# A change to a kernel

A Trainium2 kernel in raw Bass. Each change is traced through the code before it is run; then its result is given, and at the end why.

## The inputs

The reference program's inputs, by name, type and shape:

~~~text
x: float32 [1250, 512]
src: int32 [21250]
dst: int32 [21250]
edge_attr_128: float32 [21250, 128]
edge_attr_64: float32 [21250, 64]
L0_gnn_W_e: float32 [64, 512]
L0_gnn_b_e: float32 [512]
L0_gnn_W1: float32 [512, 1024]
L0_gnn_b1: float32 [1024]
L0_gnn_g1: float32 [1024]
L0_gnn_beta1: float32 [1024]
L0_gnn_W2: float32 [1024, 512]
L0_gnn_b2: float32 [512]
L0_gnn_g2: float32 [512]
L0_gnn_beta2: float32 [512]
L0_gnn_eps: float32 []
L1_gnn_W1: float32 [512, 640]
L1_gnn_b1: float32 [512]
L1_gnn_W2: float32 [512, 512]
L1_gnn_b2: float32 [512]
L1_gnn_W_ih: float32 [1536, 512]
L1_gnn_W_hh: float32 [1536, 512]
L1_gnn_b_ih: float32 [1536]
L1_gnn_b_hh: float32 [1536]
L1_gnn_gamma: float32 [512]
L1_gnn_beta: float32 [512]
L1_gnn_run_mean: float32 [512]
L1_gnn_run_var: float32 [512]
~~~

## The kernel

This version passes the check below. Parts that the changes do not touch are left out, as marked.

~~~python
from contextlib import ExitStack
import concourse.bass as bass
from concourse import mybir
F32 = mybir.dt.float32
F32R = mybir.dt.float32r
I32 = mybir.dt.int32
ALU = mybir.AluOpType
ACT = mybir.ActivationFunctionType
P = 128
N, E, D = 1250, 21250, 512
ED0, ED1 = 64, 128
H0 = 2 * D
EPS = 1e-5
KD = D // P
KH = H0 // P
# ... lines 16 to 18 left out
CHUNK = 4
CHUNKS = -(-TILES // CHUNK)
STEPS = -(-TILES // 2)
BLOCKS = -(-N // P)
RAW, ADD_BANKS, PLACE_BANKS, MSG, HOT, RING = 14, 2, 3, 6, 3, 3
SUM_LAG = 2
TURN_X = 3
BE_HI, BE_LO, WITH_BE = 64, 96, 97
COPY_AFTER, TURN_AFTER, ADD_AFTER = 0, 1, 1
FIN = 4
# ... lines 29 to 34 stand in the diff
                  ("run_mean", KD), ("run_var", KD), ("eps", 1)):
    COLS[_name] = (sum(w for _, w in COLS.values()), _k)
NCOLS = sum(w for _, w in COLS.values())
KB = 1024
def rows_in(block):
    return min(P, N - block * P)
def blocks_of(q):
    at, w = NODE_CHUNKS[q]
    return range(at // P, -(-(at + w) // P))
def gnn_program(nc, x, src, dst, attr0, attr1, W_e, b_e, W1, W2, V1h, V1e, v_b1, V2, v_b2, Wg, cols, out):
    with ExitStack() as ctx:
# ... lines 46 to 50 left out
        def sem(name):
# ... lines 52 to 66 left out
        ident = keep("ident", P)
# ... lines 68 to 71 left out
        moments = keep("moments", 2 * 4)
        minus_half = keep("minus_half", KD)
        one_eps = keep("one_eps", 1)
        gate_bias = keep("gate_bias", 2 * KD)
        bn_scale = keep("bn_scale", KD)
# ... lines 77 to 85 left out
        def vec(name, k=0):
            return col[:, COLS[name][0] + k:COLS[name][0] + k + 1]
# ... lines 88 to 125 left out
        y_t = at("y_t", [P, KD, N], F32, B0)
        rows = at("rows", [P, BLOCKS, D], F32, A0)
        V1h_raw = at("V1h_raw", [P, KD, D], F32, A0 + 20 * KB)
        V1h_hi = at("V1h_hi", [P, KD, D], F32R, B0 + 20 * KB)
        V1h_lo = at("V1h_lo", [P, KD, D], F32R, B0 + 28 * KB)
        x1_hi = at("x1_hi", [P, KD, N], F32R, B0 + 40 * KB)
        x1_lo = at("x1_lo", [P, KD, N], F32R, B0 + 60 * KB)
        table_sb = at("table_sb", [P, 2, D], F32, A0 + 56 * KB)
        vb1_bc = at("vb1_bc", [P, D], F32, B0 + 36 * KB)
        lnx = at("lnx", [P, 2, D], F32, B0 + 96 * KB)
# ... lines 136 to 153 left out
        g_z = at("g_z", [P, 2, 512], F32, B0 + 4 * KB)
        g_n = at("g_n", [P, 512], F32, B0 + 112 * KB)
        g_d = at("g_d", [P, 512], F32, B0 + 114 * KB)
        bn_t = at("bn_t", [P, KD, N], F32, B0 + 92 * KB)
# ... lines 158 to 160 left out
        assert B0 + 128 * KB + 4 * N <= nc.sbuf_usable_end
        table_dram = nc.dram_tensor("table_dram", [N, D], F32).ap()
        tables = [x, table_dram]
        banks = psum("banks", [P, 8, 512])
        bank = [banks[:, b, :] for b in range(8)]
        sum_bank = bank[4:6]
        add_bank, place_bank = bank[2:4], [bank[0], bank[1], bank[6]]
        degree_bank = bank[7]
        start_bank = bank[7]
        h_n_bank = [bank[7], bank[4], bank[3]]
        last_bank = [bank[b] for b in (5, 4, 6, 7, 0, 1, 2, 3, 0, 1)]
        misc = bank[7]
        lf_bank = bank[0]
        src_in, dst_in, we_in, cols_in, w1_in, w2_in = map(
            sem, ("src_in", "dst_in", "we_in", "cols_in", "w1_in", "w2_in"))
        x_in_done = [sem(f"x_in_done{q}") for q in range(XQ)]
        pool_consts, dst_ready, base_ready, base_copied = map(sem, ("pool_consts", "dst_ready", "base_ready", "base_copied"))
        left_ready, left_counted, flag_ready = map(sem, ("left_ready", "left_counted", "flag_ready"))
        eps_ready, x_turned, agg_start, agg_zero = map(sem, ("eps_ready", "x_turned", "agg_start", "agg_zero"))
        we_split, w1_split, w2_split = map(sem, ("we_split", "w1_split", "w2_split"))
        agg_done, agg_high, agg_low = ([sem(f"{n}{L}") for L in range(2)] for n in ("agg_done", "agg_high", "agg_low"))
        mlp_mm, mlp_out, silu_done, s_split = map(sem, ("mlp_mm", "mlp_out", "silu_done", "s_split"))
        var_ready, rstd_ready, bn_ready = map(sem, ("var_ready", "rstd_ready", "bn_ready"))
        rows_in_done, v1h_in, v1e_in, vb2_in, v2_in, wg_in = map(
            sem, ("rows_in_done", "v1h_in", "v1e_in", "vb2_in", "v2_in", "wg_in"))
        v1h_split, v1e_split, vb2_split, v2_split, wg_split = map(
            sem, ("v1h_split", "v1e_split", "vb2_split", "v2_split", "wg_split"))
        wh_in, wh_split, wn_split, h_n_mm, h_n_out = map(sem, ("wh_in", "wh_split", "wn_split", "h_n_mm", "h_n_out"))
        degree_added = sem("degree_added")
        back_turned, back_added, x1_ready, x1_turned, x1_high, x1_low = map(
            sem, ("back_turned", "back_added", "x1_ready", "x1_turned", "x1_high", "x1_low"))
        table_mm, table_ready = map(sem, ("table_mm", "table_ready"))
        table_out = [sem(f"table_out{i}") for i in range(2)]
        m_mm, m_high, m_low = map(sem, ("m_mm", "m_high", "m_low"))
        gate_mm, r_done, z_done, n_in, n_done, gru_done = map(
            sem, ("gate_mm", "r_done", "z_done", "n_in", "n_done", "gru_done"))
        fin_turned, fin_bias, fin_ready = map(sem, ("fin_turned", "fin_bias", "fin_ready"))
        fin_out = [sem(f"fin_out{i}") for i in range(FIN)]
        gate_bias_ready = sem("gate_bias_ready")
        dve_step = sem("dve_step")
        (add_mm, added, relued, low, hot_ready, summed, window_copied, window_turned, window_added,
         attr_high, attr_split) = ([sem(f"{n}{L}") for L in range(2)] for n in (
             "add_mm", "added", "relued", "low", "hot_ready", "summed", "window_copied", "window_turned",
             "window_added", "attr_high", "attr_split"))
        placed, primed = ([sem(f"{n}{L}") for L in range(2)] for n in ("placed", "primed"))
        gathered = [sem(f"gathered{i}") for i in range(RAW)]
        attr_in = [[sem(f"attr_in{L}_{i}") for i in range(RING)] for L in range(2)]
        lf_free, lf_idx_ready, lf_gathered, lf_attr_in, lf_mm, lf_msg_steps, lf_hot_ready, lf_summed, lf_copied, lf_turned, lf_added = (
            [sem(f"{n}{L}") for L in range(2)] for n in (
# ... lines 210 to 213 left out
        def wait(engine, semaphore, value):
            if not isinstance(value, int) or value > 0:
                engine.wait_ge(semaphore, value)
# ... lines 217 to 221 left out
        def rows_of(L, t):
            slot = t % RAW
            return raw[L][slot * 2 // RAW][:, slot % (RAW // 2), :]
# ... lines 225 to 229 left out
            return range(2 * j, min(TILES, 2 * j + 2))
        def edge_bank(t):
            i = t // 2
            return place_bank[i % PLACE_BANKS] if odd(t) else add_bank[i % ADD_BANKS]
        def last_step(g):
            return (min(TILES, (g + 1) * GROUP) - 1) // 2
        def chunk_tiles(c):
# ... lines 237 to 242 stand in the diff
        @block.sync
        def _(sp):
            def load_chunk(L, c):
                parts = attr_parts[L]
                wait(sp, attr_split[L], c - RING + 1)
                sp.dma_start(attr[L][0:parts, c % RING, :], attr_dram[L][:, c * CHUNK * P:(c + 1) * CHUNK * P]
                             ).then_inc(attr_in[L][c % RING], 16)
            def load_leftover_attr(L):
                sp.wait_ge(flag_ready, 1)
                left = sp.value_load(left_value, min_val=0, max_val=1)
                with sp.If(left > 0):
                    with sp.Fori(0, TILES) as t:
                        sp.wait_ge(lf_free[L], t + 1)
                        sp.dma_start(attr[L][0:attr_parts[L], 0, 0:P],
                                     attr_dram[L][:, bass.ds(t * P, P)]).then_inc(lf_attr_in[L], 16)
                    sp.wait_ge(agg_done[L], 1)
            by_block = x.rearrange("(t p) d -> p t d", p=P)
            sp.dma_start(src_sb[:, :], src[:, 0:TILES]).then_inc(src_in, 16)
            for c in range(RING):
                load_chunk(0, c)
            sp.wait_ge(add_mm[0], 1)
            for c in range(RING, CHUNKS):
                load_chunk(0, c)
                q = c - RING
                if q < XQ:
                    sp.dma_start(x_in[:, q * XB:(q + 1) * XB, :], by_block[:, q * XB:(q + 1) * XB, :]).then_inc(x_in_done[q], 16)
                k = c - 3 * RING
                if 0 <= k < KD:
                    sp.dma_start(W1_raw[:, k, :], W1[k * P:(k + 1) * P, :]).then_inc(w1_in, 16)
            load_leftover_attr(0)
            sp.wait_ge(agg_start, BLOCKS)
            sp.wait_ge(add_mm[0], TILES)
            sp.dma_start(W2_raw[:, :, :], W2.rearrange("(k p) n -> p k n", p=P)).then_inc(w2_in, 16)
            sp.wait_ge(mlp_mm, KH * 3)
            sp.dma_start(V1h_raw[:, :, :], V1h.rearrange("(k p) n -> p k n", p=P)).then_inc(v1h_in, 16)
            sp.dma_start(rows[:, :, :], by_block).then_inc(rows_in_done, 16)
            sp.dma_start(V1e_sb[:, :], V1e).then_inc(v1e_in, 16)
            sp.dma_start(vb1_bc[:, :], v_b1.partition_broadcast(P)).then_inc(rows_in_done, 16)
# ... lines 281 to 287 stand in the diff
                             ).then_inc(table_out[b % 2], 16)
                if b == BLOCKS // 2:
                    sp.wait_ge(back_turned, BLOCKS)
                    sp.wait_ge(v1h_split, 1)
                    for c in range(RING):
                        load_chunk(1, c)
            for c in range(RING, CHUNKS):
                load_chunk(1, c)
                if c == 3 * RING:
                    for i in range(2):
                        sp.wait_ge(table_out[i], 16 * (BLOCKS // 2))
                k = c - 3 * RING
                if 0 <= k < KD:
                    sp.dma_start(V2_raw[:, k, :], V2[k * P:(k + 1) * P, :]).then_inc(v2_in, 16)
            load_leftover_attr(1)
            sp.wait_ge(agg_done[1], 1)
            for m in range(KD):
                if m:
                    sp.wait_ge(wg_split, m)
                part = slice(0, (1 if m == 0 else 2) * KD * 3 * P)
                sp.dma_start(Wg_raw[:, part], Wg[m][:, part]).then_inc(wg_in, 16)
            for b in range(BLOCKS):
                sp.wait_ge(fin_ready, b + 1)
                sp.dma_start(out[b * P:b * P + rows_in(b), :], fin[0:rows_in(b), b % FIN, :]
                             ).then_inc(fin_out[b % FIN], 16)
            for i in range(FIN):
                sp.wait_ge(fin_out[i], 16 * len(range(i, BLOCKS, FIN)))
        @block.gpsimd
        def _(pool):
# ... lines 317 to 320 left out
            def wait_table(L):
                if L == 0:
                    pool.wait_ge(src_in, 16)
                else:
                    for i in range(2):
                        pool.wait_ge(table_out[i], 16 * (BLOCKS // 2))
# ... lines 327 to 358 left out
            nc.gpsimd.memset(ident[:, :], 0.0).then_inc(pool_consts, 1)
# ... lines 360 to 386 left out
        def _(pe):
            def product(acc, terms, start=True, stop=True):
                passes = [(a, b) for a_hi, a_lo, b_hi, b_lo in terms for a, b in ((a_hi, b_hi), (a_hi, b_lo), (a_lo, b_hi))]
                for i, (a, b) in enumerate(passes):
                    mm = nc.tensor.matmul(acc, a, b, start=start and i == 0,
                                          stop=stop and i == len(passes) - 1)
                return mm
            def keep_busy(turns):
                for _ in range(turns):
                    nc.tensor.transpose(bank[3][:, 0:P], ident[:, :], ident[:, :])
            def edge_product(L, t):
                i, c, ks = t // 2, t // CHUNK, slice(t % CHUNK * P, (t % CHUNK + 1) * P)
# ... lines 399 to 409 left out
                for n, (features, W) in enumerate(passes):
                    mm = nc.tensor.matmul(edge_bank(t), features, W, start=n == 0 and not odd(t),
                                          stop=n == len(passes) - 1, skip_group_check=odd(t))
                mm.then_inc(add_mm[L], 1)
            def prime(L):
                anything = (We_hi[0:1, :], x1_hi[0:1, 0, 0:D])[L]
                for b in place_bank:
                    mm = nc.tensor.matmul(b, ones_row[:, :], anything, start=True, stop=True)
# ... lines 418 to 420 left out
            def sum_product(L, t):
# ... lines 422 to 431 left out
                acc, h = sum_bank[g % 2], hot[L][:, c % HOT, t % CHUNK, :]
                if whole(L, t):
                    mm = nc.tensor.matmul(acc, h.bitcast(F32), msg_whole[:, t % MSG, :], start=start, stop=stop)
                else:
                    nc.tensor.matmul(acc, h, msg_hi[L][:, t % MSG, :], start=start, stop=False)
                    mm = nc.tensor.matmul(acc, h, msg_lo[L][:, t % MSG, :], start=False, stop=stop)
                if L == 1 and t == chunk_tiles(c).stop - 1:
                    mm = degrees(c)
                mm.then_inc(summed[L], 1)
            def degrees(c):
# ... lines 442 to 445 left out
                for t in tiles:
                    stop = t % GROUP == GROUP - 1 or t == TILES - 1
                    mm = nc.tensor.matmul(degree_bank[0:2, 0:P], ones_r[:, :], hot[1][:, c % HOT, t % CHUNK, :],
                                          start=t % GROUP == 0, stop=stop)
                return mm
            def turn_window(L, g):
                pe.wait_ge(window_copied[L], g + 1)
                for k in range(KD):
                    tr = nc.tensor.transpose(sum_bank[g % 2][:, k * P:(k + 1) * P], sums[L][:, g % 2, k * P:(k + 1) * P],
                                             ident[:, :])
                tr.then_inc(window_turned[L], 1)
            def turn_x(b):
# ... lines 458 to 462 left out
                for k in range(KD):
                    tr = nc.tensor.transpose(start_bank[:, k * P:(k + 1) * P], x_in[:, b, k * P:(k + 1) * P], ident[:, :])
                tr.then_inc(x_turned, 1)
            def edges(L):
# ... lines 467 to 469 left out
                for j in range(STEPS + SUM_LAG + TURN_AFTER):
# ... lines 471 to 473 left out
                    if L == 0 and j == TURN_X + BLOCKS + 1:
                        pe.wait_ge(left_ready, 1)
                        pe.wait_ge(agg_start, BLOCKS)
# ... lines 477 to 486 left out
            def leftover(L):
                pe.wait_ge(flag_ready, 1)
                left = pe.value_load(left_value, min_val=0, max_val=1)
                with pe.If(left > 0):
                    K, W = attr_parts[L], (We_raw, V1e_sb)[L]
                    with pe.Fori(0, TILES) as t:
                        pe.wait_ge(lf_attr_in[L], t * 16 + 16)
                        pe.wait_ge(lf_free[L], t + 1)
                        mm = nc.tensor.matmul(lf_bank[:, :], attr[L][0:K, 0, 0:P], W[0:K, :], start=True, stop=L == 1)
                        if L == 0:
                            mm = nc.tensor.matmul(lf_bank[:, :], ones[BE_HI:BE_HI + 1, :], be_raw[BE_HI:BE_HI + 1, :],
                                                  start=False, stop=True)
                        mm.then_inc(lf_mm[L], 1)
                        for b in range(BLOCKS):
                            pe.wait_ge(lf_hot_ready[L], t * BLOCKS + b + 1)
                            mm = nc.tensor.matmul(sum_bank[0][:, :], lf_hot[L][:, :], lf_msg[L][:, :], start=True, stop=True)
                            if L == 1:
                                mm = nc.tensor.matmul(degree_bank[0:2, 0:P], ones[:, 0:2], lf_hot[L][:, :], start=True, stop=True)
                            mm.then_inc(lf_summed[L], 1)
                            pe.wait_ge(lf_copied[L], t * BLOCKS + b + 1)
                            for k in range(KD):
                                tr = nc.tensor.transpose(sum_bank[1][:, k * P:(k + 1) * P], sums[L][:, 0, k * P:(k + 1) * P],
                                                         ident[:, :])
                            tr.then_inc(lf_turned[L], 1)
                    pe.wait_ge(agg_done[L], 1)
            def first_product(L, q, acc, terms, start):
                for k, term in enumerate(terms):
                    pe.wait_ge(agg_low[L], q * KD + k + 1)
                    mm = product(acc, [term], start=start and k == 0, stop=k == len(terms) - 1)
# ... lines 516 to 527 left out
            for W_hi, W_lo, X_hi, X_lo, K, M in ((W1_hi, W1_lo, h_hi, h_lo, KD, KH), (W2_hi, W2_lo, s_hi, s_lo, KH, KD)):
# ... lines 529 to 532 left out
                early = 6 if K == KH else 0
                if early:
                    pe.wait_ge(w2_split, KH)
                    pe.wait_ge(s_split, KH - 2)
                    for i, (m, q) in enumerate(each[:early]):
                        pe.wait_ge(mlp_out, n + i - 5)
                        product(bank[2 + (n + i) % 6][:, 0:NODE_CHUNKS[q][1]], terms(m, q, range(K - 2)), stop=False)
                    pe.wait_ge(s_split, KH)
                for i, (m, q) in enumerate(each):
                    if K == KD and q == 0:
                        pe.wait_ge(w1_split, m + 1)
                    if n >= 6 and i >= early:
                        pe.wait_ge(mlp_out, n - 5)
                    acc = bank[2 + n % 6][:, 0:NODE_CHUNKS[q][1]]
                    if K == KD and m == 0:
                        first_product(0, q, acc, terms(m, q, range(K)), True).then_inc(mlp_mm, 1)
                    elif i < early:
                        product(acc, terms(m, q, [K - 2, K - 1]), start=False).then_inc(mlp_mm, 1)
# ... lines 551 to 568 stand in the diff
                    pe.wait_ge(x1_ready, b + 1)
                    if b >= 2:
                        pe.wait_ge(x1_low, b - 1)
                    for k in range(KD):
# ... lines 573 to 589 stand in the diff
                product(h_n_bank[q][:, 0:w],
                        [(Wn_hi[:, k, :], Wn_lo[:, k, :], x1_hi[:, k, a:a + w], x1_lo[:, k, a:a + w]) for k in range(KD)]
                        ).then_inc(h_n_mm, 1)
            pe.wait_ge(v1e_split, 1)
            edges(1)
            leftover(1)
            def gate(m, q, source, g):
                a, w = NODE_CHUNKS[q]
                X_hi = (m_hi, x1_hi)[source][:, :, a:a + w]
                X_lo = m_lo[q][:, :, :] if source == 0 else x1_lo[:, :, a:a + w]
# ... lines 600 to 603 left out
            w = NODE_CHUNKS[0][1]
            product(bank[0][:, 0:w], gate(0, 0, 1, 0), stop=False)
            product(bank[3][:, 0:w], gate(0, 0, 1, 1), stop=False)
            n = 0
            for m in range(KD):
                ms = slice(m * P, (m + 1) * P)
                pe.wait_ge(v2_split, m + 1)
                for q, (a, w) in enumerate(NODE_CHUNKS):
# ... lines 612 to 615 left out
                    acc = bank[4 + n % 3][:, 0:w]
                    nc.tensor.matmul(acc, v_b2_hl[:, ms], deg_r[:, a:a + w], start=True, stop=False)
                    terms = [(V2_hi[:, k, ms], V2_lo[:, k, ms], r_hi[:, k, a:a + w], r_lo[:, k, a:a + w]) for k in range(KD)]
                    mm = first_product(1, q, acc, terms, False) if m == 0 else product(acc, terms, start=False)
                    mm.then_inc(m_mm, 1)
                    n += 1
            def turn_back(blocks):
                for b in blocks:
                    r = rows_in(b)
                    if b >= 8:
                        pe.wait_ge(fin_ready, b - 3)
                    for k in range(KD):
                        tr = nc.tensor.transpose(last_bank[b][0:r, k * P:(k + 1) * P], bn_t[:, k, b * P:b * P + r], ident[:, :])
                    tr.then_inc(fin_turned, 1)
            n = 0
            for m in range(KD):
                pe.wait_ge(wg_split, m + 1)
                for a, w in NODE_CHUNKS:
                    if n >= 2:
                        pe.wait_ge(z_done, n - 1)
                        pe.wait_ge(n_in, n - 1)
                    four = bank[4 * (n % 2):4 * (n % 2) + 4]
# ... lines 638 to 642 left out
                    if m:
                        product(four[1][:, 0:w], gate(m, q, 1, 2)).then_inc(gate_mm, 1)
                    if n == 3 * KD - 1:
                        pe.wait_ge(fin_ready, 2)
                    if n:
                        product(four[0][:, 0:w], gate(m, q, 1, 0), stop=False)
                    if m == 0:
                        pe.wait_ge(m_low, 3 * (KD - 1) + q + 1)
                    product(four[0][:, 0:w], gate(m, q, 0, 0), start=False).then_inc(gate_mm, 1 if m else 2)
                    if n >= 3 * KD - 2:
                        pe.wait_ge(gru_done, n)
                        turn_back(blocks_of(q - 1))
                    if n == 3 * KD - 1:
                        pe.wait_ge(fin_ready, 3)
                    if n == 1:
                        pe.wait_ge(m_low, 3 * KD)
                    product(four[2][:, 0:w], gate(m, q, 0, 2)).then_inc(gate_mm, 1)
                    if n == 3 * KD - 1:
                        pe.wait_ge(fin_ready, 4)
                    if n:
# ... lines 663 to 670 stand in the diff
                return nc.scalar.activation(to, of, ACT.Copy)
            def copy_window(L, g):
                act.wait_ge(summed[L], min(TILES, (g + 1) * GROUP))
                if g >= 2:
                    act.wait_ge(window_turned[L], g - 1)
                copy(sums[L][:, g % 2, :], sum_bank[g % 2]).then_inc(window_copied[L], 1)
            def high_features(L, c):
# ... lines 678 to 680 left out
                parts = attr_parts[L]
                copy((attr_hl, attr_hi)[L][0:parts, c % RING, :], attr[L][0:parts, c % RING, :]).then_inc(attr_high[L], 1)
# ... lines 683 to 696 left out
            def message_high(L, t):
# ... lines 698 to 702 left out
                to = msg_whole if whole(L, t) else msg_hi[L]
# ... lines 704 to 712 left out
            def edges(L):
                if L == 1:
                    act.wait_ge(table_mm, BLOCKS)
# ... lines 716 to 736 left out
            def high_of_sums(L, hi):
                act.wait_ge(agg_done[L], 1)
                for a, w in NODE_CHUNKS:
                    for k in range(KD):
                        copy(hi[:, k, a:a + w], agg[L][:, k, a:a + w]).then_inc(agg_high[L], 1)
            act.dma_start(dst_i[:, :], dst).then_inc(dst_in, 16)
            for h in range(2):
                act.dma_start(We_raw[h * ED0:(h + 1) * ED0, :], W_e).then_inc(we_in, 16)
            act.dma_start(be_raw[BE_HI:WITH_BE, :], b_e.partition_broadcast(WITH_BE - BE_HI)).then_inc(we_in, 16)
            act.dma_start(col[:, :], cols).then_inc(cols_in, 16)
            edges(0)
            high_of_sums(0, h_hi)
            def silu(c):
# ... lines 750 to 756 stand in the diff
            for c in range(KH + KD):
                if c == KH:
                    silu(c - 1)
                for q, (a, w) in enumerate(NODE_CHUNKS):
                    act.wait_ge(mlp_mm, n + 1)
                    if c >= 2 and q == 0:
                        act.wait_ge(s_split, min(c - 1, KH))
                        act.wait_ge(silu_done, c - 1)
                    nc.scalar.activation(pre[:, c % 2, a:a + w], bank[2 + n % 6][:, 0:w], ACT.Identity,
                                         bias=vec("b1", c) if c < KH else vec("b2", c - KH)).then_inc(mlp_out, 1)
                    n += 1
                    if q == 0 and c not in (0, KH):
                        silu(c - 1)
            silu(KH + KD - 1)
            for b in range(BLOCKS):
                r = rows_in(b)
                act.wait_ge(x1_turned, b + 1)
                copy(x1_hi[:, :, b * P:b * P + r], feature_major(bank[2 + b % 2])[:, :, 0:r]).then_inc(x1_high, 1)
# ... lines 775 to 777 left out
            for m in range(KD):
                for a, w in NODE_CHUNKS:
                    act.wait_ge(m_mm, n + 1)
                    copy(m_hi[:, m, a:a + w], bank[4 + n % 3][:, 0:w]).then_inc(m_high, 1)
                    n += 1
            act.wait_ge(gate_bias_ready, 1)
            def last_norm(blocks):
                for b in blocks:
                    r, at4 = rows_in(b), 4 * (b % 2)
# ... lines 787 to 789 left out
                    nc.scalar.activation(fin[0:r, b % FIN, :], last_bank[b][0:r, :], ACT.Identity,
                                         scale=moments[0:r, at4 + 2:at4 + 3],
                                         bias=moments[0:r, at4 + 3:at4 + 4]).then_inc(fin_ready, 1)
            n = 0
            for m in range(KD):
                for a, w in NODE_CHUNKS:
                    four = bank[4 * (n % 2):4 * (n % 2) + 4]
                    act.wait_ge(gate_mm, 4 * n + 2)
                    if n >= 2:
                        act.wait_ge(gru_done, n - 1)
                    nc.scalar.activation(g_r[:, n % 2, 0:w], four[0][:, 0:w], ACT.Sigmoid,
                                         bias=gate_bias[:, m:m + 1]).then_inc(r_done, 1)
                    if n >= 3 * KD - 2:
                        last_norm(blocks_of(n % 3 - 1))
                    act.wait_ge(n_in, n + 1)
                    if n:
                        act.wait_ge(gru_done, n)
# ... lines 807 to 814 stand in the diff
        def _(dve):
            steps = [0]
            def link(ins):
                steps[0] += 1
                ins.then_inc(dve_step, 1)
                dve.wait_ge(dve_step, steps[0])
            def low_part(to, value, high):
                return nc.vector.tensor_tensor(to, value, high.bitcast(F32), ALU.subtract)
            def split(hi, lo, raw):
                link(nc.vector.tensor_copy(hi, raw))
                return low_part(lo, raw, hi)
            def count_left():
                link(nc.vector.tensor_scalar(dst_left[:, :], in_window[:, :], 0.0, None, ALU.is_lt))
                link(nc.vector.scalar_tensor_tensor(dst_left[:, :], in_window[:, :], float(P - 1), dst_left[:, :],
                                                    ALU.is_gt, ALU.add))
                link(nc.vector.scalar_tensor_tensor(dst_left[:, :], dst_f[:, :], 0.0, dst_left[:, :], ALU.is_ge, ALU.mult))
                link(nc.vector.tensor_reduce(left_n[:, 0:1], dst_left[:, :], mybir.AxisListType.X, ALU.add))
# ... lines 832 to 853 left out
            nc.vector.scalar_tensor_tensor(We_hi[be, :], be_hi[be, :].bitcast(F32), ident[be, BE_HI:BE_HI + 1], be_lo[be, :],
                                           ALU.mult, ALU.add).then_inc(we_split, 1)
            dve.wait_ge(cols_in, 16)
            nc.vector.tensor_scalar(one_eps[:, :], vec("eps"), 1.0, None, ALU.add).then_inc(eps_ready, 1)
            dve.wait_ge(base_ready, 1)
            nc.vector.tensor_scalar(base_sb[:, :], misc[:, 0:GROUPS], float(N - P), None, ALU.min).then_inc(base_copied, 1)
# ... lines 860 to 873 left out
            def one_hots(L, c):
# ... lines 875 to 877 left out
                nodes = iota_f[:, :].unsqueeze(1).broadcast_to([P, len(tiles), P])
                own = in_window[:, tiles.start:tiles.stop].unsqueeze(2).broadcast_to([P, len(tiles), P])
                nc.vector.tensor_tensor(hot[L][:, c % HOT, 0:len(tiles), :], nodes, own, ALU.is_equal).then_inc(hot_ready[L], 1)
# ... lines 881 to 885 left out
            def add_product(L, t):
                wait_gathered(dve, L, t)
                dve.wait_ge(add_mm[L], t + 1)
                nc.vector.tensor_tensor(rows_of(L, t), edge_bank(t), rows_of(L, t),
                                        ALU.add).then_inc(added[L], 1)
            def add_window(L, g):
# ... lines 892 to 899 left out
                here = agg[L][:, :, bass.ds(first_node, P)]
                nc.vector.tensor_tensor(here, feature_major(sum_bank[g % 2]), here, ALU.add).then_inc(window_added[L], 1)
                if L == 1:
                    if g:
                        dve.wait_ge(degree_added, g)
                    here = deg_r[:, bass.ds(first_node, P)]
# ... lines 906 to 950 left out
            def leftover(L):
                dve.wait_ge(flag_ready, 1)
                left = dve.value_load(left_value, min_val=0, max_val=1)
                with dve.If(left > 0):
# ... lines 955 to 958 left out
                    with dve.Fori(0, TILES) as t:
# ... lines 960 to 962 left out
                        nc.vector.tensor_tensor(lf_msg[L][:, :], lf_bank[:, :], rows_of(L, RAW // 2),
                                                ALU.add).then_inc(lf_msg_steps[L], 1)
# ... lines 965 to 968 left out
                        for b in range(BLOCKS):
# ... lines 970 to 972 left out
                            dve.wait_ge(lf_summed[L], t * BLOCKS + b + 1)
                            if L == 1:
                                here = deg_r[:, b * P:b * P + r]
                                nc.vector.tensor_tensor(here, degree_bank[0:2, 0:r], here.bitcast(F32),
                                                        ALU.add).then_inc(lf_added[1], 1)
                            nc.vector.tensor_copy(sums[L][:, 0, :], sum_bank[0][:, :]).then_inc(lf_copied[L], 1)
                            dve.wait_ge(lf_turned[L], t * BLOCKS + b + 1)
                            here = agg[L][:, :, b * P:b * P + r]
                            nc.vector.tensor_tensor(here, feature_major(sum_bank[1])[:, :, 0:r], here, ALU.add
                                                    ).then_inc(lf_added[L], 1)
                            dve.wait_ge(lf_added[L], (t * BLOCKS + b + 1) * (1 + L))
# ... lines 984 to 988 left out
            def low_of_sums(L, hi, lo):
                for q, (a, w) in enumerate(NODE_CHUNKS):
# ... lines 991 to 993 left out
            def add_stats(slot, parts, q, value):
                at = slot * 18 + q * 6
                return nc.vector.bn_stats(stats[0:parts, at:at + 6], value)
            def variance(slot, parts, n):
                link(nc.vector.bn_aggr(moments[0:parts, slot * 4:slot * 4 + 2], stats[0:parts, slot * 18:slot * 18 + 6 * n]))
                at4 = slot * 4 + 1
                nc.vector.tensor_scalar(moments[0:parts, at4:at4 + 1], moments[0:parts, at4:at4 + 1], EPS, None,
                                        ALU.add).then_inc(var_ready, 1)
            edges(0)
            low_of_sums(0, h_hi, h_lo)
            rstds = [0]
            def rstd_now():
                rstds[0] += 1
# ... lines 1007 to 1012 stand in the diff
                dve.wait_ge(silu_done, c + 1)
                split(s_hi[:, c, :], s_lo[:, c, :], pre[:, c % 2, :]).then_inc(s_split, 1)
            for c in range(KH + KD):
                for q in range(3):
                    if q or not 0 < c < KH:
                        i = node_stats(c, q)
                link(i)
# ... lines 1020 to 1027 stand in the diff
                                             ALU.mult))
                nc.vector.tensor_tensor(moments[:, at4 + 3:at4 + 4], beta, moments[:, at4 + 3:at4 + 4],
                                        ALU.subtract).then_inc(bn_ready, 1)
                if c < KH:
                    if c == 0:
                        dve.wait_ge(w2_in, 16)
                    for k in range(KH):
                        if k * (KH - W1_FIRST) // KH == c:
                            split_w2(k)
                    if c < KH - 1:
                        node_stats(c + 1, 0)
                    split_hidden(c)
                if c == KH:
                    dve.wait_ge(v1h_in, 16)
                    split(V1h_hi[:, :, :], V1h_lo[:, :, :], V1h_raw[:, :, :]).then_inc(v1h_split, 1)
                if c == KH + 1:
                    dve.wait_ge(v1h_split, 1)
                    dve.wait_ge(v1e_in, 16)
                    split(V1e_hi[:, :], V1e_lo[:, :], V1e_sb[:, :]).then_inc(v1e_split, 1)
                    dve.wait_ge(vb2_in, 16)
                    link(split(v_b2_hl[:, :], v_b2_raw[:, :], v_b2_raw[:, :]))
# ... lines 1049 to 1076 stand in the diff
                    dve.wait_ge(x1_high, b + 1)
                    low_part(x1_lo[:, :, b * P:b * P + r], feature_major(bank[2 + b % 2])[:, :, 0:r],
                             x1_hi[:, :, b * P:b * P + r]).then_inc(x1_low, 1)
                b = t - 3
                if b >= 0:
                    r = rows_in(b)
                    dve.wait_ge(table_mm, b + 1)
                    if b >= 2:
                        dve.wait_ge(table_out[b % 2], 16 * (b // 2))
                    nc.vector.tensor_tensor(table_sb[0:r, b % 2, :], bank[4 + b % 2][0:r, :], vb1_bc[0:r, :],
                                            ALU.add).then_inc(table_ready, 1)
                    if b == BLOCKS - 3:
# ... lines 1089 to 1096 left out
            def split_gates(m):
                dve.wait_ge(wg_in, 16 * (m + 1))
                parts = 1 if m == 0 else 2
                flat = (t[:, 0:parts, :, :, :].rearrange("p a k g n -> p (a k g n)") for t in (Wg_hi[m % 2], Wg_lo[m % 2]))
                split(*flat, Wg_raw[:, 0:parts * KD * 3 * P]).then_inc(wg_split, 1)
            n = 0
            for m in range(KD):
                for q, (a, w) in enumerate(NODE_CHUNKS):
                    dve.wait_ge(m_high, n + 1)
                    low_part(m_lo[q][:, m, :], bank[4 + n % 3][:, 0:w], m_hi[:, m, a:a + w]).then_inc(m_low, 1)
# ... lines 1107 to 1110 left out
            nc.vector.tensor_tensor(gate_bias[:, :], col[:, at_ih:at_ih + 2 * KD], col[:, at_hh:at_hh + 2 * KD],
                                    ALU.add).then_inc(gate_bias_ready, 1)
            at_var = COLS["run_var"][0]
            nc.vector.tensor_scalar(bn_scale[:, :], col[:, at_var:at_var + KD], EPS, None, ALU.add).then_inc(var_ready, 1)
# ... lines 1115 to 1119 left out
            def last_blocks(blocks):
                def last_bias(b):
                    r, at4 = rows_in(b), 4 * (b % 2)
                    rstd_now()
                    nc.vector.scalar_tensor_tensor(moments[0:r, at4 + 3:at4 + 4], moments[0:r, at4:at4 + 1], -1.0,
                                                   moments[0:r, at4 + 2:at4 + 3], ALU.mult, ALU.mult).then_inc(fin_bias, 1)
# ... lines 1126 to 1136 left out
            for m in range(KD):
                for q, (a, w) in enumerate(NODE_CHUNKS):
                    if n >= 3 * KD - 2:
                        last_blocks(blocks_of(q - 1))
                    four = bank[4 * (n % 2):4 * (n % 2) + 4]
                    gr, gz, gn, gd = g_r[:, n % 2, 0:w], g_z[:, n % 2, 0:w], g_n[:, 0:w], g_d[:, 0:w]
                    gh, gb = g_h[:, 0:w], g_b[:, 0:w]
                    link(nc.vector.tensor_tensor(gh, x1_hi[:, m, a:a + w].bitcast(F32), x1_lo[:, m, a:a + w].bitcast(F32),
                                                 ALU.add))
                    link(nc.vector.tensor_scalar(gb, gh, 2.0, bn_bias[:, m:m + 1], ALU.mult, ALU.add))
                    dve.wait_ge(r_done, n + 1)
                    dve.wait_ge(gate_mm, 4 * n + 3)
                    hidden = four[1][:, 0:w] if m else h_n0[:, a:a + w]
                    link(nc.vector.scalar_tensor_tensor(gr, hidden, vec("b_hh", 2 * KD + m), gr, ALU.add, ALU.mult))
# ... lines 1151 to 1161 stand in the diff
            last_blocks(blocks_of(2))
def kernel(**inputs):
    import numpy as np
    import concourse.bacc as bacc
    from concourse.bass_utils import run_bass_kernel_spmd
    a = {k: np.asarray(v) for k, v in inputs.items()}
    def by_tile(index, fill, tiles=TILES):
        full = np.full(tiles * P, fill, index.dtype)
# ... lines 1170 to 1175 left out
    x = np.zeros((BLOCKS * P, D), a["x"].dtype)
    x[:N] = a["x"]
    vectors = {"b1": a["L0_gnn_b1"], "g1": a["L0_gnn_g1"], "beta1": a["L0_gnn_beta1"], "b2": a["L0_gnn_b2"],
# ... lines 1179 to 1207 left out
~~~

## The check

Each version is built for the chip and then run in the instruction-level simulator with its race detector on. The run must end, and the outputs must be finite and agree with the reference within bounds. A version can fail by a data race, a semaphore race, a deadlock, NaN or inf, wrong values, a read of memory that it has not written, or a refusal by the build. The simulator fills memory that was never written with NaN and refuses most reads of bytes that still belong to an earlier tile.

## Change 1, to the kernel above

~~~diff
--- before.py
+++ after.py
@@ -29,6 +29,8 @@
 XB = 2
 XQ = BLOCKS // XB
 NODE_CHUNKS = [(0, 4 * P), (4 * P, 3 * P), (7 * P, N - 7 * P)]
+LAST_PIECES = [(0, P), (P, 3 * P), (4 * P, 3 * P), (7 * P, N - 7 * P)]
+AHEAD = 2
 COLS = {}
 for _name, _k in (("b1", KH), ("g1", KH), ("beta1", KH), ("b2", KD), ("g2", KD), ("beta2", KD),
                   ("b_ih", 3 * KD), ("b_hh", 3 * KD), ("gamma", KD), ("beta", KD),
@@ -237,6 +239,9 @@
             return range(c * CHUNK, min(TILES, (c + 1) * CHUNK))
         def chunk_done(c):
             return chunk_tiles(c).stop
+        def pieces(n):
+            w = NODE_CHUNKS[n % 3][1]
+            return [(0, w)] if n < 3 * KD - 1 else [(at, min(P, w - at)) for at in range(0, w, P)]
         def feature_major(b):
             return b[:, :].rearrange("p (k n) -> p k n", k=KD)
         block = ctx.enter_context(nc.Block())
@@ -281,7 +286,7 @@
             sp.dma_start(v_b2_raw[:, :], v_b2.partition_broadcast(2)).then_inc(vb2_in, 16)
             for b in range(BLOCKS):
                 if b == 0:
-                    sp.wait_ge(silu_done, KH + KD + 2)
+                    sp.wait_ge(silu_done, KH + KD - 1 + len(LAST_PIECES))
                     sp.dma_start(Wh_raw[:, :], Wg[0][:, KD * 3 * P:2 * KD * 3 * P]).then_inc(wh_in, 16)
                 sp.wait_ge(table_ready, b + 1)
                 sp.dma_start(table_dram[b * P:b * P + rows_in(b), :], table_sb[0:rows_in(b), b % 2, :]
@@ -551,18 +556,37 @@
                     else:
                         product(acc, terms(m, q, range(K))).then_inc(mlp_mm, 1)
                     n += 1
+            def add_back(t, k):
+                return nc.tensor.matmul(bank[t][:, k * P:(k + 1) * P], y_t[:, k, t * P:(t + 1) * P], ident[:, :],
+                                        start=False, stop=True)
+            def turn_y(t):
+                r = rows_in(t)
+                for i, (a, _) in enumerate(LAST_PIECES):
+                    if t == a // P:
+                        pe.wait_ge(silu_done, KH + KD + i)
+                if t < AHEAD:
+                    add_back(t, KD - 1).then_inc(back_turned, 1)
+                    return
+                if t < 2 * AHEAD:
+                    pe.wait_ge(x1_ready, t - AHEAD + 1)
+                else:
+                    pe.wait_ge(back_added, t - 2 * AHEAD + 1)
+                for k in range(KD):
+                    tr = nc.tensor.transpose(bank[t % 2][0:r, k * P:(k + 1) * P], y_t[:, k, t * P:t * P + r], ident[:, :])
+                tr.then_inc(back_turned, 1)
+            pe.wait_ge(rows_in_done, 32)
+            pe.wait_ge(silu_done, KH + KD - 1)
+            for t in range(AHEAD):
+                nc.tensor.matmul(bank[t], ident[:, :], rows[:, t, :], start=True, stop=False)
+                for k in range(KD - 1):
+                    add_back(t, k)
             pe.wait_ge(mlp_out, 3 * (KH + KD))
+            keep_busy(8)
             for t in range(BLOCKS + 3):
-                if t < BLOCKS:
-                    r = rows_in(t)
-                    for q in range(3):
-                        if t == blocks_of(q).start:
-                            pe.wait_ge(silu_done, KH + KD + q)
-                    if t >= 2:
-                        pe.wait_ge(back_added, t - 1)
-                    for k in range(KD):
-                        tr = nc.tensor.transpose(bank[t % 2][0:r, k * P:(k + 1) * P], y_t[:, k, t * P:t * P + r], ident[:, :])
-                    tr.then_inc(back_turned, 1)
+                if t < BLOCKS and not AHEAD <= t < 2 * AHEAD:
+                    turn_y(t)
+                    if t == AHEAD - 1:
+                        keep_busy(12)
                 b = t - 2
                 if 0 <= b < BLOCKS:
                     r = rows_in(b)
@@ -573,17 +597,24 @@
                         tr = nc.tensor.transpose(bank[2 + b % 2][:, k * P:k * P + r], rows[0:r, b, k * P:(k + 1) * P],
                                                  ident[0:r, 0:r])
                     tr.then_inc(x1_turned, 1)
+                if AHEAD <= t < 2 * AHEAD:
+                    turn_y(t)
                 b = t - 3
                 if b >= 0:
                     r = rows_in(b)
-                    pe.wait_ge(x1_low, b + 1)
                     if b == 0:
                         pe.wait_ge(v1h_split, 1)
                     if b >= 2:
                         pe.wait_ge(table_ready, b - 1)
-                    product(bank[4 + b % 2][0:r, :],
-                            [(x1_hi[:, k, b * P:b * P + r], x1_lo[:, k, b * P:b * P + r], V1h_hi[:, k, :], V1h_lo[:, k, :])
-                             for k in range(KD)]).then_inc(table_mm, 1)
+                    acc, nodes = bank[4 + b % 2][0:r, :], slice(b * P, b * P + r)
+                    pe.wait_ge(x1_high, b + 1)
+                    for k in range(KD):
+                        nc.tensor.matmul(acc, x1_hi[:, k, nodes], V1h_hi[:, k, :], start=k == 0, stop=False)
+                        nc.tensor.matmul(acc, x1_hi[:, k, nodes], V1h_lo[:, k, :], start=False, stop=False)
+                    pe.wait_ge(x1_low, b + 1)
+                    for k in range(KD):
+                        mm = nc.tensor.matmul(acc, x1_lo[:, k, nodes], V1h_hi[:, k, :], start=False, stop=k == KD - 1)
+                    mm.then_inc(table_mm, 1)
             pe.wait_ge(table_ready, BLOCKS)
             pe.wait_ge(wn_split, 1)
             for q, (a, w) in enumerate(NODE_CHUNKS):
@@ -663,8 +694,9 @@
                         product(four[3][:, 0:w], gate(m, q, 1, 1), stop=False)
                     product(four[3][:, 0:w], gate(m, q, 0, 1), start=False).then_inc(gate_mm, 1)
                     n += 1
-            pe.wait_ge(gru_done, n)
-            turn_back(blocks_of(2))
+            for i, b in enumerate(blocks_of(2)):
+                pe.wait_ge(gru_done, n + i)
+                turn_back([b])
         @block.scalar
         def _(act):
             def copy(to, of):
@@ -750,7 +782,7 @@
                 act.wait_ge(bn_ready, c + 1)
                 to = pre[:, c % 2, :] if c < KH else y_t[:, c - KH, :]
                 at4 = 4 * (c % 2)
-                for a, w in NODE_CHUNKS if c == KH + KD - 1 else [(0, N)]:
+                for a, w in LAST_PIECES if c == KH + KD - 1 else [(0, N)]:
                     nc.scalar.activation(to[:, a:a + w], pre[:, c % 2, a:a + w], ACT.Silu, scale=moments[:, at4 + 2:at4 + 3],
                                          bias=moments[:, at4 + 3:at4 + 4]).then_inc(silu_done, 1)
             n = 0
@@ -807,8 +839,11 @@
                     nc.scalar.activation(g_n[:, 0:w], g_r[:, n % 2, 0:w], ACT.Tanh,
                                          bias=vec("b_ih", 2 * KD + m)).then_inc(n_done, 1)
                     act.wait_ge(gate_mm, 4 * n + 4)
-                    nc.scalar.activation(g_z[:, n % 2, 0:w], four[3][:, 0:w], ACT.Sigmoid,
-                                         bias=gate_bias[:, KD + m:KD + m + 1]).then_inc(z_done, 1)
+                    first = pieces(n)[0][1]
+                    for here in (slice(0, first), slice(first, w)):
+                        if here.start < w:
+                            nc.scalar.activation(g_z[:, n % 2, here], four[3][:, here], ACT.Sigmoid,
+                                                 bias=gate_bias[:, KD + m:KD + m + 1]).then_inc(z_done, 1)
                     n += 1
             last_norm(blocks_of(2))
         @block.vector
@@ -1007,6 +1042,9 @@
                 dve.wait_ge(rstd_ready, rstds[0])
             def node_stats(c, q):
                 a, w = NODE_CHUNKS[q]
+                if c == KH + KD - 1:
+                    dve.wait_ge(mlp_mm, 3 * c + q + 1)
+                    return add_stats(c % 2, P, q, bank[2 + (3 * c + q) % 6][:, 0:w])
                 dve.wait_ge(mlp_out, 3 * c + q + 1)
                 return add_stats(c % 2, P, q, pre[:, c % 2, a:a + w])
             def split_hidden(c):
@@ -1020,8 +1058,10 @@
                 variance(c % 2, P, 3)
                 if c + W1_FIRST < KH:
                     split_w1(c + W1_FIRST)
+                at4 = 4 * (c % 2)
+                if c == KH + KD - 1:
+                    link(nc.vector.tensor_tensor(moments[:, at4:at4 + 1], moments[:, at4:at4 + 1], vec("b2", KD - 1), ALU.add))
                 rstd_now()
-                at4 = 4 * (c % 2)
                 g, beta = (vec("g1", c), vec("beta1", c)) if c < KH else (vec("g2", c - KH), vec("beta2", c - KH))
                 link(nc.vector.tensor_tensor(moments[:, at4 + 2:at4 + 3], moments[:, at4 + 2:at4 + 3], g, ALU.mult))
                 link(nc.vector.tensor_tensor(moments[:, at4 + 3:at4 + 4], moments[:, at4:at4 + 1], moments[:, at4 + 2:at4 + 3],
@@ -1049,28 +1089,32 @@
                     link(nc.vector.tensor_scalar(v_b2_raw[:, :], v_b2_raw[:, :], ident[0:2, 1:2], None, ALU.mult))
                     nc.vector.scalar_tensor_tensor(v_b2_hl[:, :], v_b2_hl[:, :].bitcast(F32), ident[0:2, 0:1], v_b2_raw[:, :],
                                                    ALU.mult, ALU.add).then_inc(vb2_split, 1)
-            def normalize(to, parts, slot):
+            def normalize(to, value, parts, slot):
                 rstd_now()
-                return nc.vector.tensor_scalar(to, lnx[0:parts, slot, :], moments[0:parts, slot * 4:slot * 4 + 1],
+                return nc.vector.tensor_scalar(to, value, moments[0:parts, slot * 4:slot * 4 + 1],
                                                moments[0:parts, slot * 4 + 2:slot * 4 + 3], ALU.subtract, ALU.mult)
             dve.wait_ge(rows_in_done, 32)
             for t in range(BLOCKS + 3):
                 if t < BLOCKS:
                     r = rows_in(t)
                     dve.wait_ge(back_turned, t + 1)
-                    if t == 1:
-                        dve.wait_ge(silu_done, KH + KD + 2)
-                    if t >= 2:
+                    if t < AHEAD:
+                        link(add_stats(t % 2, r, 0, bank[t][0:r, :]))
+                        if t == 1:
+                            normalize(rows[:, 0, :], bank[0], P, 0).then_inc(x1_ready, 1)
+                            dve.wait_ge(silu_done, KH + KD - 1 + len(LAST_PIECES))
+                    else:
                         dve.wait_ge(x1_ready, t - 1)
-                    i = nc.vector.tensor_tensor(lnx[0:r, t % 2, :], bank[t % 2][0:r, :], rows[0:r, t, :], ALU.add)
-                    i.then_inc(back_added, 1)
-                    dve.wait_ge(back_added, t + 1)
-                    link(add_stats(t % 2, r, 0, lnx[0:r, t % 2, :]))
+                        i = nc.vector.tensor_tensor(lnx[0:r, t % 2, :], bank[t % 2][0:r, :], rows[0:r, t, :], ALU.add)
+                        i.then_inc(back_added, 1)
+                        dve.wait_ge(back_added, t - AHEAD + 1)
+                        link(add_stats(t % 2, r, 0, lnx[0:r, t % 2, :]))
                     variance(t % 2, r, 1)
                 b = t - 1
-                if 0 <= b < BLOCKS:
+                if 0 < b < BLOCKS:
                     r = rows_in(b)
-                    normalize(rows[0:r, b, :], r, b % 2).then_inc(x1_ready, 1)
+                    value = bank[b] if b < AHEAD else lnx[0:r, b % 2, :]
+                    normalize(rows[0:r, b, :], value, r, b % 2).then_inc(x1_ready, 1)
                 b = t - 2
                 if 0 <= b < BLOCKS:
                     r = rows_in(b)
@@ -1151,11 +1195,14 @@
                     nc.vector.tensor_tensor(gr, gr, four[2][:, 0:w], ALU.add).then_inc(n_in, 1)
                     dve.wait_ge(n_done, n + 1)
                     link(nc.vector.tensor_tensor(gd, gh, gn, ALU.subtract))
-                    dve.wait_ge(z_done, n + 1)
-                    link(nc.vector.tensor_tensor(gd, gd, gz, ALU.mult))
-                    link(nc.vector.tensor_tensor(gd, gd, gn, ALU.add))
-                    nc.vector.scalar_tensor_tensor(bn_t[:, m, a:a + w], gd, bn_scale[:, m:m + 1], gb,
-                                                   ALU.mult, ALU.add).then_inc(gru_done, 1)
+                    link(nc.vector.scalar_tensor_tensor(gb, gn, bn_scale[:, m:m + 1], gb, ALU.mult, ALU.add))
+                    for i, (at, n_cols) in enumerate(pieces(n)):
+                        here = slice(at, at + n_cols)
+                        dve.wait_ge(z_done, n + 1 + min(i, 1))
+                        link(nc.vector.scalar_tensor_tensor(gd[:, here], gd[:, here], bn_scale[:, m:m + 1], gz[:, here],
+                                                            ALU.mult, ALU.mult))
+                        nc.vector.tensor_tensor(bn_t[:, m, a + at:a + at + n_cols], gd[:, here], gb[:, here],
+                                                ALU.add).then_inc(gru_done, 1)
                     n += 1
                     if q == 0 and m + 1 < KD:
                         split_gates(m + 1)
~~~

### Trace

1. The diff, in order.
- Constants: `LAST_PIECES` = (0,128),(128,384),(512,384),(896,354), and `AHEAD` = 2.
- `pieces(n)`: the whole chunk for n < 11; (0,128),(128,128),(256,98) for n = 11.
- Sync: the wait before the `Wh_raw` load becomes `silu_done` ≥ 11 + 4 = 15.
- PE: blocks 0 and 1 of `rows` and `y_t` are summed in banks 0 and 1; `keep_busy` writes bank 3; `turn_y` transposes the other blocks; the table product is split around `x1_high` and `x1_low`; the final `turn_back` goes block by block on `gru_done`.
- ACT: the last `silu` writes four pieces; the last `g_z` is written in two slices.
- DVE: `node_stats` for c = 11 reads PSUM after `mlp_mm`, not `pre` after `mlp_out`; `b2` is added to the mean; blocks 0 and 1 are normalized straight from PSUM; the GRU tail is in pieces.

2. Silu counts. KH + KD = 12. Silus 0 to 10 give 11 increments and the last gives 12, 13, 14, 15. `turn_y` waits 12+i at t = 0, 1, 4, 7, which are the pieces' first blocks. t = 0 needs columns 0:128 (12), t = 1 needs 128:256 (13), and t = 9 needs 1152:1250, in the piece 896:1250 (15). Counts agree.

3. Early accumulation. After `pe.wait_ge(rows_in_done, 32)` and `silu_done` ≥ 11, PE runs `matmul(bank[t], ident, rows[:, t, :], start=True, stop=False)`, then `add_back` for k = 0..2, which reads `y_t` slices written by silus 8, 9 and 10. k = 3 follows piece 12 or 13. The identity matmul sets the bits on all 512 columns and the later ones have `start=False`, so they add. MLP products use `bank[2 + n % 6]`, banks 2 to 7, so 0 and 1 are free. Whether the group check accepts several `stop=True` slices is not printed, and no verdict rests on it.

4. Reuse of banks 0 and 1. t = 2 waits `x1_ready` ≥ 1, after DVE normalized from bank 0. t = 3 waits ≥ 2. t = 4 waits `back_added` ≥ 1, the add of t = 2; t = 9 waits ≥ 6, the add of t = 7. Is there a cycle? PE at t = 2 needs `x1_ready` 1, which DVE gives at t = 1 after `back_turned` 2. DVE at t = 2 needs `back_turned` 3, which `turn_y(2)` gives. PE at t = 3 needs `x1_ready` 2, given by DVE at the end of t = 2. No cycle.

5. `keep_busy` writes bank 3 after `mlp_out` ≥ 36. Bank 3 last held n = 31, already copied. DVE's new PSUM reads for n = 33, 34, 35 are banks 5, 6, 7. No overlap with bank 3.

6. Statistics for c = 11. Formerly every `node_stats` waited `mlp_out` ≥ 3c+q+1. Now:
`dve.wait_ge(mlp_mm, 3 * c + q + 1)` and `add_stats(c % 2, P, q, bank[2 + (3 * c + q) % 6][:, 0:w])`.
Adding `vec("b2", 3)` to the mean makes up for the bias, and the variance does not need it. The mean is column at4, while `var_ready` announces at4+1, so values hold. The removed wait needs a list of what it protected.

7. What did `mlp_out` ≥ 36 protect? ACT writes `pre[:, 1, a:a + w]` for c = 11 with increments 34, 35, 36 of `mlp_out`. Then comes `silu(KH + KD - 1)`, which is printed whole: `act.wait_ge(bn_ready, c + 1)`, then activations reading `pre[:, c % 2, a:a + w]`. Before the change `bn_ready` = 12 implied that DVE had seen `mlp_out` = 36, so the write of `pre` was complete before ACT read it.

8. Is there another path in the new code? `bn_ready` 12 follows DVE's stats, which follow `mlp_mm` 36. PE reached product n = 35 after `pe.wait_ge(mlp_out, n - 5)`, that is 30. ACT's own waits after writing are `silu(10)`'s `bn_ready` 11 and the `mlp_mm` waits, none of which covers 34 to 36. The `rstd_ready` producer is left out, but the signal it answers is `var_ready`, which comes from DVE. PE's `pe.wait_ge(mlp_out, 36)` comes after the last `mlp_mm` and feeds nothing that DVE needs for `bn_ready` 12. So ACT's write of `pre[:, 1, 896:1250]` and ACT's read of it have only program order between them.

9. Does program order on ACT suffice? The Trainium skill's VectorE page ("VectorE: DVE Perf Modes") says a same-engine read-after-write needs a semaphore, and names a stale ScalarE accumulator result used as the next op's scale. The kernel agrees: before reusing `pre`, ACT waits on its own counter with `act.wait_ge(silu_done, c - 1)`, and DVE waits on `dve_step` after each `link`. The suspicion stays open as a real unordered write and read of `pre`.

10. A second effect of the same wait. ACT reads bank 5 for n = 33 after `mlp_mm` ≥ 34, and DVE reads bank 5 after `mlp_mm` ≥ 34 too. Nothing orders them; likewise banks 6 and 7. The Trainium skill's PSUM page counts ScalarE-read against VectorE-read on one bank and quadrant as a `PSUM_COLLISION`. Whether this simulator flags read against read is not known, but it is the same class of fault.

11. DVE blocks 0 and 1. At t = 1, stats of bank 1 are linked, then `normalize(rows[:, 0, :], bank[0], P, 0)` uses the first rstd. PE's reads of `rows[:, 0, :]` precede `back_turned` 2 and matmuls complete in order. `lnx` is first written at t = 2, after `silu_done` ≥ 15. Each instruction has one PSUM tensor input. This closes.

12. Table product. The high terms wait `x1_high` ≥ b+1 and the low terms wait `x1_low` ≥ b+1. The stationary and moving operands are the same pairs as `product` made. `v1h_split` and `table_ready` waits stay ahead. Closed.

13. GRU tail. n = 11: `gru_done` goes 12, 13, 14, and PE waits 12, 13, 14 for blocks 7, 8, 9. ACT gives `z_done` 12 and 13, and DVE waits 12, 13, 13. The algebra `(gh-gn)*scale*z + (gn*scale + gb)` equals the old form. The two linked ops give order for `gb` and `gd`. Closed.

14. Weighing. Counts, banks and values of the restructured parts hold. The decisive fault is the dropped `mlp_out` wait for c = 11: ACT's last `silu` reads `pre` with nothing waiting for ACT's own writes 34 to 36, on every schedule. The unordered reads of banks 5 to 7 by ACT and DVE add to it. The forecast is a data race.

Verdict before the run: it fails with a data race (chance of passing: 12 in 100).

### Result

The version failed with a data race.

~~~text
PsumBankConflict: PSUM bank conflict (core 0): Activation READ(banks) and the earlier DVE READ(banks) both use PSUM bank 5, partitions 0-31, and nothing orders them: the earlier instruction is DVE instruction #503 and engine Activation is only synchronized with DVE instructions through #488.
Prior Instruction I-10927 : DVE BNStats wait:S[mlp_mm]>=34 out=[dt.float32@stats_59_set+18:[[36, 128], [1, 6]]] in=[dt.float32@banks_set+2560:[[4096, 128], [1, 512]]] 
Current Instruction I-8441 : ACT Activation wait:S[silu_done]>=10 out=[dt.float32@pre_120_set+1250:[[2500, 128], [1, 512]]] in=[dt.float32@banks_set+2560:[[4096, 128], [1, 512]], dt.float32@col_58_set+27:[[77, 128], [1, 1]], 1, 0] func=ActivationFunctionType.Identity  update:S[mlp_out]++1
~~~

## Trying a fix

Steps 6, 8 and 10 found it. I-10927, DVE's `BNStats` for n = 33, and I-8441, ACT's copy into `pre`, both read bank 5 after `mlp_mm` ≥ 34. The repair must order each pair, stats first, and restore what `mlp_out` and `silu_done` ordered around `pre` and `moments`.

~~~diff
--- before.py
+++ after.py
@@ -200,4 +200,5 @@
         fin_out = [sem(f"fin_out{i}") for i in range(FIN)]
         gate_bias_ready = sem("gate_bias_ready")
+        last_stats = sem("last_stats")
         dve_step = sem("dve_step")
         (add_mm, added, relued, low, hot_ready, summed, window_copied, window_turned, window_added,
@@ -792,4 +793,6 @@
                 for q, (a, w) in enumerate(NODE_CHUNKS):
                     act.wait_ge(mlp_mm, n + 1)
+                    if c == KH + KD - 1:
+                        act.wait_ge(last_stats, q + 1)
                     if c >= 2 and q == 0:
                         act.wait_ge(s_split, min(c - 1, KH))
@@ -800,4 +803,5 @@
                     if q == 0 and c not in (0, KH):
                         silu(c - 1)
+            act.wait_ge(mlp_out, 3 * (KH + KD))
             silu(KH + KD - 1)
             for b in range(BLOCKS):
@@ -1044,6 +1048,7 @@
                 a, w = NODE_CHUNKS[q]
                 if c == KH + KD - 1:
+                    dve.wait_ge(silu_done, c - 1)
                     dve.wait_ge(mlp_mm, 3 * c + q + 1)
-                    return add_stats(c % 2, P, q, bank[2 + (3 * c + q) % 6][:, 0:w])
+                    return add_stats(c % 2, P, q, bank[2 + (3 * c + q) % 6][:, 0:w]).then_inc(last_stats, 1)
                 dve.wait_ge(mlp_out, 3 * c + q + 1)
                 return add_stats(c % 2, P, q, pre[:, c % 2, a:a + w])
@@ -1055,5 +1060,8 @@
                     if q or not 0 < c < KH:
                         i = node_stats(c, q)
-                link(i)
+                if c < KH + KD - 1:
+                    link(i)
+                else:
+                    dve.wait_ge(last_stats, 3)
                 variance(c % 2, P, 3)
                 if c + W1_FIRST < KH:
~~~

`last_stats` 1, 2, 3 puts each DVE read of banks 5, 6, 7 before ACT's read, and `mlp_out` ≥ 36 orders the last `silu` behind the `pre` writes. No cycle shows: the stats need `silu_done` 10 and products that need only `mlp_out` 30. The risks are one more semaphore and a second race among the change's other parts, such as the early sums or the GRU pieces, which the first stop hid; both look small. Chance of passing: 82 in 100.

The patched version stopped with an error in the simulator.

~~~text
RuntimeError: I-4283: start=False matmul into banks outside an open accumulation group in that PSUM bank (none started, already stopped, or the data belongs to another group): missing start=True?
~~~

### A second try, on top of the first

The first fault no longer stops the run: bank 5 passes, and a refusal that it hid now shows. The message gives I-4283, `banks` and a closed group, but no bank number. The early sums fit: they wait `silu_done` ≥ 11, reached only after ACT's n = 33 copy. One `start=True` matmul opens all 512 columns of `bank[t]`; `add_back(t, 0)` writes 128 of them with `stop=True`; `add_back(t, 1)` then adds with `start=False` to a bank whose group has stopped. Step 3 left this check open. Here, without `skip_group_check`, each `stop=True` needs its own start. Giving each 128-column slice an identity matmul and then its `add_back` supplies four groups. A later start clears the bank's bits but leaves finished data. Stopping only at k = 3 would leave one group whose last write covers only a quarter of it.

~~~diff
--- before.py
+++ after.py
@@ -579,7 +579,9 @@
             pe.wait_ge(silu_done, KH + KD - 1)
             for t in range(AHEAD):
-                nc.tensor.matmul(bank[t], ident[:, :], rows[:, t, :], start=True, stop=False)
-                for k in range(KD - 1):
-                    add_back(t, k)
+                for k in range(KD):
+                    nc.tensor.matmul(bank[t][:, k * P:(k + 1) * P], ident[:, :], rows[:, t, k * P:(k + 1) * P],
+                                     start=True, stop=False)
+                    if k < KD - 1:
+                        add_back(t, k)
             pe.wait_ge(mlp_out, 3 * (KH + KD))
             keep_busy(8)
~~~

Each group now opens and closes on one slice, and slice 3 stays open in its own bank until `turn_y` adds piece 12 or 13; nothing else writes banks 0 and 1 meanwhile. The sums and the increments are unchanged. What remains is a later fault in the normalization or the GRU pieces that neither run reached, or a matmul precision difference; the traced counts make both unlikely. Chance of passing: 84 in 100.

The patched version passed the check.

The run confirms both repairs together (not run on a chip): ordered bank reads cure the race, and one group per 128-column slice meets the simulator's rule. ACT's copies 33 to 35 no longer overlap DVE's statistics. Putting the statistics first was a choice, since either order of the two reads keeps them apart, and of the steps that the first try names only step 10 names the bank reads. `dve.wait_ge(silu_done, c - 1)` may be more order than needed: DVE had already waited `mlp_out` 33, which follows `silu(9)` on ACT. ACT's wait on `mlp_out` was not tested alone.

## Why change 1 failed

Two rules decide the case. The first is the race message's, and the PSUM page of the Trainium skill holds it too: two engines on one bank and quadrant need an order, reads included. Before the change ACT alone read banks 5, 6 and 7 at this point, and DVE took its statistics from `pre` after `mlp_out`.

The second is the simulator's: a `start=False` matmul without `skip_group_check` needs an open group in its bank, and `stop=True` on a slice had closed it. The change brought in these sums; before it, PE transposed `y_t` and DVE added `rows`. The PSUM page says that `last_mm` has no observable effect on hardware, so by it the refused adds would still have accumulated. The second patch therefore computes the same sums and only satisfies the simulator's check; the first patch removes the fault that a chip would meet.

A chip would be harmed when the two reads overlap: the PSUM page measured ScalarE-read against VectorE-read as a `PSUM_COLLISION` with mostly wrong data. This kernel on a chip: not run.

The trace in hindsight. The forecast of a data race was right. Its leading cause was not the reported one: step 14 calls the missing wait around `pre` "The decisive fault" and says the bank reads "add to it". The run stopped at the n = 33 read of bank 5, which ACT issues before its last `silu`. Step 10 settles the case; its doubt, whether "this simulator flags read against read", is answered yes.

ACT reading `pre` without waiting for its own writes 34 to 36 was never reported. The patched version orders it with `act.wait_ge(mlp_out, 3 * (KH + KD))`; no run tested that line alone.

Step 3 left the group check open, saying "no verdict rests on it". The failing version was built and reached the simulator, so the builder accepted the slices. The simulator did not: with the race gone, the first try stopped on them.

To carry over. When a statistic is moved from an SBUF copy to the PSUM bank that another engine also reads, check that something orders the two reads, and list what the dropped wait on the copy protected, the copying engine's own later read included. When sums are built slice by slice in one bank, check that each `start=False` matmul finds its group still open.
